# A change to a kernel

A Trainium2 kernel in Tile. Each change is traced through the code before it is run; then its result is given, and at the end why.

## The kernel

This version passes the check below.

~~~python
from contextlib import ExitStack
import concourse.bass as bass
import concourse.tile as tile
from concourse import mybir
from concourse.masks import make_identity
from concourse._compat import with_exitstack
F32 = mybir.dt.float32
BF16 = mybir.dt.bfloat16
I32 = mybir.dt.int32
AF = mybir.ActivationFunctionType
OP = mybir.AluOpType
AX = mybir.AxisListType
P = 128
NEG = -2.0 ** 53
SLOPE = 0.2
EPS = 1e-5
HEADS = [8, 4, 1, 8]
ELU = [False, True, True, False]
GROUP = 4
@with_exitstack
def kernel_body(ctx: ExitStack, tc: tile.TileContext, x, adj, ws, avs, out):
    nc = tc.nc
    N, F = x.shape
    NT = (N + P - 1) // P
    KC = F // P
    NL = len(HEADS)
    CH = 4 * P
    NCH = (N + CH - 1) // CH
    CUT = NCH // 2
    CUTS = [(0, CUT * CH), (CUT * CH, N)]
    EW = max(b - a for a, b in CUTS)
    def rows(t):
        return min(P, N - t * P)
    const = ctx.enter_context(tc.tile_pool(name="const", bufs=1))
    wpool = ctx.enter_context(tc.tile_pool(name="wpool", bufs=1))
    vpool = ctx.enter_context(tc.tile_pool(name="vpool", bufs=NT))
    dpool = ctx.enter_context(tc.tile_pool(name="dpool", bufs=GROUP))
    gpool = ctx.enter_context(tc.tile_pool(name="gpool", bufs=2))
    epool = ctx.enter_context(tc.tile_pool(name="epool", bufs=3))
    mpool = ctx.enter_context(tc.tile_pool(name="mpool", bufs=2))
    tpool = ctx.enter_context(tc.tile_pool(name="tpool", bufs=4))
    work = ctx.enter_context(tc.tile_pool(name="work", bufs=2))
    small = ctx.enter_context(tc.tile_pool(name="small", bufs=4))
    dram = ctx.enter_context(tc.tile_pool(name="dram", bufs=1, space=bass.MemoryType.DRAM))
    ps_t = ctx.enter_context(tc.tile_pool(name="ps_t", bufs=4, space=bass.MemoryType.PSUM))
    ps_o = ctx.enter_context(tc.tile_pool(name="ps_o", bufs=2, space=bass.MemoryType.PSUM))
    ps_s = ctx.enter_context(tc.tile_pool(name="ps_s", bufs=1, space=bass.MemoryType.PSUM))
    ident = const.tile([P, P], F32, name="ident")
    make_identity(nc, ident)
    minus_half = const.tile([P, 1], F32, name="minus_half")
    nc.gpsimd.memset(minus_half, -0.5)
    mask_d = [dram.tile([rows(t), N], BF16, name=f"mask_{t}") for t in range(NT)]
    diag_d = [dram.tile([rows(t), rows(t)], BF16, name=f"diag_{t}") for t in range(NT)]
    x_d = [[x[t * P:t * P + rows(t), :] for t in range(NT)]]
    for l in range(1, NL):
        x_d.append([dram.tile([rows(t), F], F32, name=f"x_{l}_{t}") for t in range(NT)])
    x_d.append([out[t * P:t * P + rows(t), :] for t in range(NT)])
    def first_mask(t):
        p = rows(t)
        m = mpool.tile([P, N], BF16, name="m")
        step = CH
        for c0 in range(0, N, step):
            c1 = min(N, c0 + step)
            a = work.tile([P, step], I32, name="a")
            nc.sync.dma_start(a[:p, :c1 - c0], adj[t * P:t * P + p, c0:c1])
            nc.vector.tensor_scalar(m[:p, c0:c1], a[:p, :c1 - c0], 0.0, NEG, OP.is_le, OP.mult)
            d0 = t * P - c0
            if 0 <= d0 < c1 - c0:
                dg = work.tile([P, P], BF16, name="dg")
                nc.vector.tensor_copy(dg[:p, :p], m[:p, t * P:t * P + p])
                nc.sync.dma_start(diag_d[t], dg[:p, :p])
                loop = work.tile([P, P], F32, name="loop")
                nc.vector.tensor_tensor(loop[:p, :p], a[:p, d0:d0 + p], ident[:p, :p], OP.add)
                nc.vector.tensor_scalar(m[:p, t * P:t * P + p], loop[:p, :p], 0.0, NEG, OP.is_le,
                                        OP.mult)
        nc.sync.dma_start(mask_d[t], m[:p, :])
        return m
    def load_mask(t, self_edges):
        p = rows(t)
        m = mpool.tile([P, N], BF16, name="m")
        if self_edges:
            nc.sync.dma_start(m[:p, :], mask_d[t])
            return m
        d0, d1 = t * P, t * P + p
        if d0:
            nc.sync.dma_start(m[:p, :d0], mask_d[t][:, :d0])
        nc.sync.dma_start(m[:p, d0:d1], diag_d[t])
        if d1 < N:
            nc.sync.dma_start(m[:p, d1:], mask_d[t][:, d1:])
        return m
    def project(l):
        H = HEADS[l]
        D = F // H
        w = wpool.tile([P, KC, F], F32, name="w")
        nc.scalar.dma_start(w, ws[l].rearrange("(k p) n -> p k n", p=P))
        wa = wpool.tile([P, KC, 16], F32, name="wa")
        for s in range(2):
            av = work.tile([P, F], F32, name="xt")
            nc.scalar.dma_start(av, bass.AP(tensor=avs[l].tensor, offset=avs[l].offset + s * F,
                                            ap=[[0, P], [1, F]]))
            for k in range(KC):
                prod = work.tile([P, F], F32, name="o1")
                nc.vector.tensor_mul(prod, w[:, k, :], av)
                nc.vector.tensor_reduce(wa[:, k, s * H:(s + 1) * H],
                                        prod.rearrange("p (h d) -> p h d", d=D), AX.X, OP.add)
        sc = wpool.tile([P, NT, 16], F32, name="sc")
        sc4 = wpool.tile([P, NT, 8], F32, name="sc4")
        scs = wpool.tile([P, NT, 8], F32, name="scs")
        vs = []
        for t in range(NT):
            p = rows(t)
            xt = work.tile([P, F], F32, name="xt")
            nc.sync.dma_start(xt[:p], x_d[l][t])
            st = small.tile([P, nc.vector.BN_STATS_DIM], F32, name="st")
            nc.vector.bn_stats(st[:p], xt[:p])
            mv = small.tile([P, nc.vector.BN_AGGR_DIM], F32, name="mv")
            nc.vector.bn_aggr(mv[:p], st[:p])
            ve = small.tile([P, 1], F32, name="ve")
            nc.gpsimd.tensor_scalar_add(ve[:p], mv[:p, 1:2], EPS)
            rstd = small.tile([P, 1], F32, name="rstd")
            nc.gpsimd.tensor_tensor(rstd[:p], ve[:p], minus_half[:p], OP.pow)
            xn = work.tile([P, F], F32, name="o1")
            nc.vector.tensor_scalar(xn[:p], xt[:p], mv[:p, 0:1], rstd[:p], OP.subtract, OP.mult)
            pt = ps_t.tile([P, KC, P], F32, name="pt")
            for k in range(KC):
                nc.tensor.transpose(pt[:, k, :p], xn[:p, k * P:(k + 1) * P], ident[:p, :p])
            hT = tpool.tile([P, KC, P], F32, name="pT")
            nc.scalar.activation(hT[:, :, :p], pt[:, :, :p], AF.Relu)
            po = ps_o.tile([P, F], F32, name="po")
            pa = ps_s.tile([P, 16], F32, name="pa")
            for k in range(KC):
                nc.tensor.matmul(po[:p], hT[:, k, :p], w[:, k, :], start=(k == 0), stop=(k == KC - 1))
            for k in range(KC):
                nc.tensor.matmul(pa[:p, :2 * H], hT[:, k, :p], wa[:, k, :2 * H], start=(k == 0),
                                 stop=(k == KC - 1))
            v = vpool.tile([P, F], F32, name="v")
            nc.scalar.activation(v[:p], po[:p], AF.Copy)
            nc.vector.tensor_copy(sc[:p, t, :2 * H], pa[:p, :2 * H])
            nc.gpsimd.tensor_scalar_mul(sc4[:p, t, :H], sc[:p, t, :H], 1.0 / SLOPE - 1.0)
            nc.gpsimd.tensor_scalar_mul(scs[:p, t, :H], sc[:p, t, :H], SLOPE)
            vs.append(v)
        return vs, sc, sc4, scs
    def source_row(l, sc, h):
        d = dpool.tile([P, N], F32, name="d")
        col = HEADS[l] + h
        for c in range(NCH):
            pt = ps_t.tile([P, 4, P], F32, name="pt")
            for t in range(4 * c, min(NT, 4 * c + 4)):
                p = rows(t)
                nc.tensor.transpose(pt[:, t - 4 * c, :p], sc[:p, t, col:col + 1].to_broadcast([p, P]),
                                    ident[:p, :p])
            c0, c1 = c * CH, min(N, c * CH + CH)
            src = pt.rearrange("p a b -> p (a b)")[:, :c1 - c0]
            if c % 2:
                nc.scalar.activation(d[:, c0:c1], src, AF.Copy)
            else:
                nc.vector.tensor_copy(d[:, c0:c1], src)
        return d
    def weights(t, m, d, s, s4, ss, den):
        p = rows(t)
        g = gpool.tile([P, N], F32, name="g")
        top = small.tile([P, 1], F32, name="top")
        nc.vector.tensor_tensor_reduce(out=g[:p], in0=m[:p, :], in1=d[:p], op0=OP.add, op1=OP.max,
                                       scale=1.0, scalar=-3.0e38, accum_out=top[:p])
        nz = small.tile([P, 1], F32, name="nz")
        nc.vector.tensor_scalar(nz[:p], top[:p], s, -1.0, OP.add, OP.mult)
        low = small.tile([P, 1], F32, name="low")
        nc.vector.scalar_tensor_tensor(low[:p], nz[:p], SLOPE, nz[:p], OP.mult, OP.min)
        shift = small.tile([P, 1], F32, name="shift")
        nc.vector.tensor_add(shift[:p], low[:p], ss)
        es = []
        for k, (c0, c1) in enumerate(CUTS):
            e = epool.tile([P, EW], F32, name="e")
            nc.scalar.activation(e[:p, :c1 - c0], g[:p, c0:c1], AF.Relu, bias=s4, scale=1.0 / SLOPE - 1.0)
            nc.vector.tensor_add(g[:p, c0:c1], g[:p, c0:c1], e[:p, :c1 - c0])
            nc.scalar.activation(e[:p, :c1 - c0], g[:p, c0:c1], AF.Exp, bias=shift[:p], scale=SLOPE,
                                 accum_out=den[:, k:k + 1])
            es.append(e)
        return es
    def mix(t, es, vs, c0, c1, po):
        p = rows(t)
        pts = {}
        def turn(c):
            pt = ps_t.tile([P, 4, P], F32, name="pt")
            pT = tpool.tile([P, 4, P], F32, name="pT")
            js = range(4 * c, min(NT, 4 * c + 4))
            for j in js:
                e0 = j * P - CUTS[c >= CUT][0]
                nc.tensor.transpose(pt[:rows(j), j - 4 * c, :p], es[c >= CUT][:p, e0:e0 + rows(j)],
                                    ident[:p, :p])
            full = sum(rows(j) == P for j in js)
            if full:
                if c % 2:
                    nc.scalar.activation(pT[:, :full, :p], pt[:, :full, :p], AF.Copy)
                else:
                    nc.vector.tensor_copy(pT[:, :full, :p], pt[:, :full, :p])
            if full < len(js):
                r = rows(js[-1])
                nc.vector.tensor_copy(pT[:r, full, :p], pt[:r, full, :p])
            pts[c] = pT
        def multiply(c):
            pT = pts.pop(c)
            for j in range(4 * c, min(NT, 4 * c + 4)):
                r = rows(j)
                nc.tensor.matmul(po[:p, :c1 - c0], pT[:r, j - 4 * c, :p], vs[j][:r, c0:c1],
                                 start=(j == 0), stop=(j == NT - 1))
        lag = 2
        for c in range(NCH + lag):
            if c < NCH:
                turn(c)
            if c >= lag:
                multiply(c - lag)
    for l in range(NL):
        H = HEADS[l]
        D = F // H
        G = min(H, GROUP)
        vs, *scores = project(l)
        sc = scores[0]
        for g0 in range(0, H, G):
            drows = [source_row(l, sc, g0 + i) for i in range(G)]
            o0, o1 = g0 * D, (g0 + G) * D
            wd = o1 - o0
            for t in range(NT):
                p = rows(t)
                m = first_mask(t) if l == 0 and g0 == 0 else load_mask(t, l < 2)
                xt = work.tile([P, F], F32, name="xt")
                nc.sync.dma_start(xt[:p, :wd], x_d[l][t][:, o0:o1])
                den = small.tile([P, GROUP, 2], F32, name="den")
                po = ps_o.tile([P, F], F32, name="po")
                for i in range(G):
                    h = g0 + i
                    es = weights(t, m, drows[i], *(a[:p, t, h:h + 1] for a in scores), den[:p, i])
                    mix(t, es, vs, h * D, (h + 1) * D, po[:, i * D:(i + 1) * D])
                rden = small.tile([P, GROUP], F32, name="rden")
                nc.vector.tensor_add(rden[:p, :G], den[:p, :G, 0], den[:p, :G, 1])
                nc.vector.reciprocal(rden[:p, :G], rden[:p, :G])
                y = work.tile([P, F], F32, name="o1")
                nc.vector.tensor_tensor(y[:p, :wd].rearrange("p (h d) -> p h d", d=D),
                                        po[:p, :wd].rearrange("p (h d) -> p h d", d=D),
                                        rden[:p, :G].unsqueeze(2).to_broadcast([p, G, D]), OP.mult)
                if ELU[l]:
                    neg = work.tile([P, F], F32, name="neg", bufs=1)
                    nc.vector.tensor_scalar_min(neg[:p, :wd], y[:p, :wd], 0.0)
                    th = work.tile([P, F], F32, name="th", bufs=1)
                    nc.scalar.activation(th[:p, :wd], neg[:p, :wd], AF.Tanh, scale=0.5)
                    nc.scalar.activation(neg[:p, :wd], neg[:p, :wd], AF.Exp)
                    nc.vector.scalar_tensor_tensor(th[:p, :wd], neg[:p, :wd], 1.0, th[:p, :wd], OP.add,
                                                   OP.mult)
                    nc.vector.scalar_tensor_tensor(y[:p, :wd], y[:p, :wd], 0.0, th[:p, :wd], OP.max,
                                                   OP.add)
                nc.vector.tensor_add(y[:p, :wd], y[:p, :wd], xt[:p, :wd])
                nc.scalar.dma_start(x_d[l + 1][t][:, o0:o1], y[:p, :wd])
def kernel(x, adj, L0_gnn_W, L0_gnn_a_src, L0_gnn_a_dst, L1_gnn_W, L1_gnn_a_l, L1_gnn_a_r, L2_gnn_W,
           L2_gnn_attn, L3_gnn_W, L3_gnn_a):
    import numpy as np
    import concourse.bacc as bacc
    from concourse.bass_utils import run_bass_kernel_spmd
    def pair(a, b):
        return np.ascontiguousarray(np.stack([np.asarray(a).reshape(-1), np.asarray(b).reshape(-1)]))
    W0, W3 = np.asarray(L0_gnn_W), np.asarray(L3_gnn_W)
    a2, a3 = np.asarray(L2_gnn_attn), np.asarray(L3_gnn_a)
    F, d3 = W0.shape[1], W3.shape[2]
    arrays = {
        "x": np.asarray(x),
        "adj": np.asarray(adj),
        "w0": np.ascontiguousarray(W0.T),
        "w1": np.asarray(L1_gnn_W),
        "w2": np.asarray(L2_gnn_W),
        "w3": np.ascontiguousarray(W3.transpose(1, 0, 2)).reshape(F, -1),
        "a0": pair(L0_gnn_a_src, L0_gnn_a_dst),
        "a1": pair(L1_gnn_a_l, L1_gnn_a_r),
        "a2": pair(a2[:F], a2[F:]),
        "a3": pair(a3[:, :d3], a3[:, d3:]),
    }
    arrays = {f"in_{k}": np.ascontiguousarray(v) for k, v in arrays.items()}
    nc = bacc.Bacc("TRN2", target_bir_lowering=False, num_devices=1)
    aps = {k: nc.dram_tensor(k, v.shape, mybir.dt.from_np(v.dtype), kind="ExternalInput").ap()
           for k, v in arrays.items()}
    out = nc.dram_tensor("out", arrays["in_x"].shape, F32, kind="ExternalOutput").ap()
    with tile.TileContext(nc) as tc:
        kernel_body(tc, aps["in_x"], aps["in_adj"], [aps[f"in_w{l}"] for l in range(4)],
                              [aps[f"in_a{l}"] for l in range(4)], out)
    r = run_bass_kernel_spmd(nc, [arrays], core_ids=[0])
    return r.results[0]["out"]
~~~

## The check

Each version is built for the chip and then run in the instruction-level simulator with its race detector on. The run must end, and the outputs must be finite and agree with the reference within bounds. A version can fail by a data race, a semaphore race, a deadlock, NaN or inf, wrong values, a read of memory that it has not written, or a refusal by the build. The simulator fills memory that was never written with NaN and refuses most reads of bytes that still belong to an earlier tile. Tile gives a tile its slot at its first write; tiles of one tag take their slots in the order in which the code first writes them, while other ready work may be reordered; a deadlock over slots is found when the kernel is built.

## Change 1, to the kernel above

~~~diff
--- before.py
+++ after.py
@@ -5,112 +5,116 @@
 from concourse.masks import make_identity
 from concourse._compat import with_exitstack
 F32 = mybir.dt.float32
-BF16 = mybir.dt.bfloat16
+U8 = mybir.dt.uint8
 I32 = mybir.dt.int32
 AF = mybir.ActivationFunctionType
 OP = mybir.AluOpType
 AX = mybir.AxisListType
 P = 128
-NEG = -2.0 ** 53
 SLOPE = 0.2
 EPS = 1e-5
+TINY = 1e-37
 HEADS = [8, 4, 1, 8]
+SELF = [True, True, False, False]
 ELU = [False, True, True, False]
-GROUP = 4
+BANK = 512
 @with_exitstack
-def kernel_body(ctx: ExitStack, tc: tile.TileContext, x, adj, ws, avs, out):
+def kernel_body(ctx: ExitStack, tc: tile.TileContext, x, adjT, ws, avs, out):
     nc = tc.nc
     N, F = x.shape
     NT = (N + P - 1) // P
     KC = F // P
     NL = len(HEADS)
-    CH = 4 * P
-    NCH = (N + CH - 1) // CH
-    CUT = NCH // 2
-    CUTS = [(0, CUT * CH), (CUT * CH, N)]
-    EW = max(b - a for a, b in CUTS)
+    HF = F // 2
     def rows(t):
         return min(P, N - t * P)
+    def width(blks):
+        return min(N, (blks[-1] + 1) * P) - blks[0] * P
+    def split(n):
+        cuts = [(NT * i + n - 1) // n for i in range(n + 1)]
+        return [list(range(a, b)) for a, b in zip(cuts, cuts[1:])]
+    CHUNKS = [split(2), split(2), split(6), split(2)]
+    WMAX = max(len(b) for c in CHUNKS for b in c) * P
     const = ctx.enter_context(tc.tile_pool(name="const", bufs=1))
     wpool = ctx.enter_context(tc.tile_pool(name="wpool", bufs=1))
-    vpool = ctx.enter_context(tc.tile_pool(name="vpool", bufs=NT))
-    dpool = ctx.enter_context(tc.tile_pool(name="dpool", bufs=GROUP))
-    gpool = ctx.enter_context(tc.tile_pool(name="gpool", bufs=2))
-    epool = ctx.enter_context(tc.tile_pool(name="epool", bufs=3))
-    mpool = ctx.enter_context(tc.tile_pool(name="mpool", bufs=2))
-    tpool = ctx.enter_context(tc.tile_pool(name="tpool", bufs=4))
+    vpool = ctx.enter_context(tc.tile_pool(name="vpool", bufs=NT + (NT + 1) // 2))
+    cpool = ctx.enter_context(tc.tile_pool(name="cpool", bufs=2))
+    xpool = ctx.enter_context(tc.tile_pool(name="xpool", bufs=15))
+    apool = ctx.enter_context(tc.tile_pool(name="apool", bufs=3))
+    mpool = ctx.enter_context(tc.tile_pool(name="mpool", bufs=4))
+    epool = ctx.enter_context(tc.tile_pool(name="epool", bufs=5))
     work = ctx.enter_context(tc.tile_pool(name="work", bufs=2))
     small = ctx.enter_context(tc.tile_pool(name="small", bufs=4))
     dram = ctx.enter_context(tc.tile_pool(name="dram", bufs=1, space=bass.MemoryType.DRAM))
-    ps_t = ctx.enter_context(tc.tile_pool(name="ps_t", bufs=4, space=bass.MemoryType.PSUM))
-    ps_o = ctx.enter_context(tc.tile_pool(name="ps_o", bufs=2, space=bass.MemoryType.PSUM))
-    ps_s = ctx.enter_context(tc.tile_pool(name="ps_s", bufs=1, space=bass.MemoryType.PSUM))
+    ps_o = ctx.enter_context(tc.tile_pool(name="ps_o", bufs=5, space=bass.MemoryType.PSUM))
+    ps_t = ctx.enter_context(tc.tile_pool(name="ps_t", bufs=1, space=bass.MemoryType.PSUM))
+    ps_v = ctx.enter_context(tc.tile_pool(name="ps_v", bufs=1, space=bass.MemoryType.PSUM))
     ident = const.tile([P, P], F32, name="ident")
     make_identity(nc, ident)
     minus_half = const.tile([P, 1], F32, name="minus_half")
     nc.gpsimd.memset(minus_half, -0.5)
-    mask_d = [dram.tile([rows(t), N], BF16, name=f"mask_{t}") for t in range(NT)]
-    diag_d = [dram.tile([rows(t), rows(t)], BF16, name=f"diag_{t}") for t in range(NT)]
+    ones = const.tile([P, 1], F32, name="ones")
+    nc.gpsimd.memset(ones, 1.0)
+    loops_d = [dram.tile([rows(t), N], U8, name=f"loops_{t}") for t in range(NT)]
+    plain_d = [dram.tile([rows(t), N], U8, name=f"plain_{t}") for t in range(NT)]
     x_d = [[x[t * P:t * P + rows(t), :] for t in range(NT)]]
     for l in range(1, NL):
         x_d.append([dram.tile([rows(t), F], F32, name=f"x_{l}_{t}") for t in range(NT)])
     x_d.append([out[t * P:t * P + rows(t), :] for t in range(NT)])
-    def first_mask(t):
-        p = rows(t)
-        m = mpool.tile([P, N], BF16, name="m")
-        step = CH
-        for c0 in range(0, N, step):
-            c1 = min(N, c0 + step)
-            a = work.tile([P, step], I32, name="a")
-            nc.sync.dma_start(a[:p, :c1 - c0], adj[t * P:t * P + p, c0:c1])
-            nc.vector.tensor_scalar(m[:p, c0:c1], a[:p, :c1 - c0], 0.0, NEG, OP.is_le, OP.mult)
+    def first_mask(t, blks):
+        p, c0, wd = rows(t), blks[0] * P, width(blks)
+        a = epool.tile([P, WMAX], I32, name="a", tag="e")
+        nc.sync.dma_start(a[:p, :wd], adjT[t * P:t * P + p, c0:c0 + wd])
+        m = mpool.tile([P, WMAX], U8, name="m")
+        nc.vector.tensor_scalar(m[:p, :wd], a[:p, :wd], 0.0, None, OP.is_gt)
+        if t in blks:
             d0 = t * P - c0
-            if 0 <= d0 < c1 - c0:
-                dg = work.tile([P, P], BF16, name="dg")
-                nc.vector.tensor_copy(dg[:p, :p], m[:p, t * P:t * P + p])
-                nc.sync.dma_start(diag_d[t], dg[:p, :p])
-                loop = work.tile([P, P], F32, name="loop")
-                nc.vector.tensor_tensor(loop[:p, :p], a[:p, d0:d0 + p], ident[:p, :p], OP.add)
-                nc.vector.tensor_scalar(m[:p, t * P:t * P + p], loop[:p, :p], 0.0, NEG, OP.is_le,
-                                        OP.mult)
-        nc.sync.dma_start(mask_d[t], m[:p, :])
+            dg = work.tile([P, P], U8, name="dg")
+            nc.vector.tensor_copy(dg[:p, :p], m[:p, d0:d0 + p])
+            loop = work.tile([P, P], F32, name="loop")
+            nc.vector.tensor_tensor(loop[:p, :p], a[:p, d0:d0 + p], ident[:p, :p], OP.add)
+            nc.vector.tensor_scalar(m[:p, d0:d0 + p], loop[:p, :p], 0.0, None, OP.is_gt)
+            nc.sync.dma_start(plain_d[t][:, t * P:t * P + p], dg[:p, :p])
+            if d0:
+                nc.sync.dma_start(plain_d[t][:, c0:t * P], m[:p, :d0])
+            if d0 + p < wd:
+                nc.sync.dma_start(plain_d[t][:, t * P + p:c0 + wd], m[:p, d0 + p:wd])
+        else:
+            nc.sync.dma_start(plain_d[t][:, c0:c0 + wd], m[:p, :wd])
+        nc.sync.dma_start(loops_d[t][:, c0:c0 + wd], m[:p, :wd])
         return m
-    def load_mask(t, self_edges):
-        p = rows(t)
-        m = mpool.tile([P, N], BF16, name="m")
-        if self_edges:
-            nc.sync.dma_start(m[:p, :], mask_d[t])
-            return m
-        d0, d1 = t * P, t * P + p
-        if d0:
-            nc.sync.dma_start(m[:p, :d0], mask_d[t][:, :d0])
-        nc.sync.dma_start(m[:p, d0:d1], diag_d[t])
-        if d1 < N:
-            nc.sync.dma_start(m[:p, d1:], mask_d[t][:, d1:])
+    def load_mask(l, t, blks):
+        p, c0, wd = rows(t), blks[0] * P, width(blks)
+        m = mpool.tile([P, WMAX], U8, name="m")
+        nc.sync.dma_start(m[:p, :wd], (loops_d if SELF[l] else plain_d)[t][:, c0:c0 + wd])
         return m
-    def project(l):
-        H = HEADS[l]
-        D = F // H
-        w = wpool.tile([P, KC, F], F32, name="w")
-        nc.scalar.dma_start(w, ws[l].rearrange("(k p) n -> p k n", p=P))
-        wa = wpool.tile([P, KC, 16], F32, name="wa")
-        for s in range(2):
-            av = work.tile([P, F], F32, name="xt")
-            nc.scalar.dma_start(av, bass.AP(tensor=avs[l].tensor, offset=avs[l].offset + s * F,
-                                            ap=[[0, P], [1, F]]))
-            for k in range(KC):
-                prod = work.tile([P, F], F32, name="o1")
-                nc.vector.tensor_mul(prod, w[:, k, :], av)
-                nc.vector.tensor_reduce(wa[:, k, s * H:(s + 1) * H],
-                                        prod.rearrange("p (h d) -> p h d", d=D), AX.X, OP.add)
-        sc = wpool.tile([P, NT, 16], F32, name="sc")
-        sc4 = wpool.tile([P, NT, 8], F32, name="sc4")
-        scs = wpool.tile([P, NT, 8], F32, name="scs")
-        vs = []
-        for t in range(NT):
-            p = rows(t)
-            xt = work.tile([P, F], F32, name="xt")
-            nc.sync.dma_start(xt[:p], x_d[l][t])
+    class Layer:
+        def __init__(self, l):
+            self.l, self.H, self.D = l, HEADS[l], F // HEADS[l]
+            H, D = self.H, self.D
+            self.DV = D + 1 if H > 1 else D
+            self.w = wpool.tile([P, KC, 2, HF + 8], F32, name="w")
+            nc.scalar.dma_start(self.w[:, :, :, :HF],
+                                ws[l].rearrange("(k p) (s n) -> p k s n", p=P, s=2))
+            for s in range(2):
+                av = work.tile([P, F], F32, name="av", tag="xn")
+                nc.scalar.dma_start(av, bass.AP(tensor=avs[l].tensor, offset=avs[l].offset + s * F,
+                                                ap=[[0, P], [1, F]]))
+                for k in range(KC):
+                    prod = work.tile([P, F], F32, name="prod", tag="y")
+                    nc.vector.tensor_mul(prod.rearrange("p (s n) -> p s n", s=2),
+                                         self.w[:, k, :, :HF],
+                                         av.rearrange("p (s n) -> p s n", s=2))
+                    nc.vector.tensor_reduce(self.w[:, k, s, HF:HF + H],
+                                            prod.rearrange("p (h d) -> p h d", d=D), AX.X, OP.add)
+            self.ab = cpool.tile([P, NT, 2, 8], F32, name="ab")
+            nc.gpsimd.memset(self.ab, 0.0)
+            self.c = cpool.tile([P, NT, 8], F32, name="c")
+            self.hs = cpool.tile([P, NT, KC], F32, name="hs")
+            self.aT = dram.tile([NT * H, P], F32, name=f"aT_{l}")
+            self.vs = [None] * NT
+        def project(self, t, xt):
+            l, H, D, p = self.l, self.H, self.D, rows(t)
             st = small.tile([P, nc.vector.BN_STATS_DIM], F32, name="st")
             nc.vector.bn_stats(st[:p], xt[:p])
             mv = small.tile([P, nc.vector.BN_AGGR_DIM], F32, name="mv")
@@ -119,137 +123,169 @@
             nc.gpsimd.tensor_scalar_add(ve[:p], mv[:p, 1:2], EPS)
             rstd = small.tile([P, 1], F32, name="rstd")
             nc.gpsimd.tensor_tensor(rstd[:p], ve[:p], minus_half[:p], OP.pow)
-            xn = work.tile([P, F], F32, name="o1")
+            xn = work.tile([P, F], F32, name="xn")
             nc.vector.tensor_scalar(xn[:p], xt[:p], mv[:p, 0:1], rstd[:p], OP.subtract, OP.mult)
             pt = ps_t.tile([P, KC, P], F32, name="pt")
             for k in range(KC):
                 nc.tensor.transpose(pt[:, k, :p], xn[:p, k * P:(k + 1) * P], ident[:p, :p])
-            hT = tpool.tile([P, KC, P], F32, name="pT")
+            hT = work.tile([P, KC, P], F32, name="hT")
             nc.scalar.activation(hT[:, :, :p], pt[:, :, :p], AF.Relu)
-            po = ps_o.tile([P, F], F32, name="po")
-            pa = ps_s.tile([P, 16], F32, name="pa")
-            for k in range(KC):
-                nc.tensor.matmul(po[:p], hT[:, k, :p], w[:, k, :], start=(k == 0), stop=(k == KC - 1))
-            for k in range(KC):
-                nc.tensor.matmul(pa[:p, :2 * H], hT[:, k, :p], wa[:, k, :2 * H], start=(k == 0),
-                                 stop=(k == KC - 1))
-            v = vpool.tile([P, F], F32, name="v")
-            nc.scalar.activation(v[:p], po[:p], AF.Copy)
-            nc.vector.tensor_copy(sc[:p, t, :2 * H], pa[:p, :2 * H])
-            nc.gpsimd.tensor_scalar_mul(sc4[:p, t, :H], sc[:p, t, :H], 1.0 / SLOPE - 1.0)
-            nc.gpsimd.tensor_scalar_mul(scs[:p, t, :H], sc[:p, t, :H], SLOPE)
-            vs.append(v)
-        return vs, sc, sc4, scs
-    def source_row(l, sc, h):
-        d = dpool.tile([P, N], F32, name="d")
-        col = HEADS[l] + h
-        for c in range(NCH):
-            pt = ps_t.tile([P, 4, P], F32, name="pt")
-            for t in range(4 * c, min(NT, 4 * c + 4)):
-                p = rows(t)
-                nc.tensor.transpose(pt[:, t - 4 * c, :p], sc[:p, t, col:col + 1].to_broadcast([p, P]),
-                                    ident[:p, :p])
-            c0, c1 = c * CH, min(N, c * CH + CH)
-            src = pt.rearrange("p a b -> p (a b)")[:, :c1 - c0]
-            if c % 2:
-                nc.scalar.activation(d[:, c0:c1], src, AF.Copy)
+            if not SELF[l]:
+                nc.vector.tensor_reduce(self.hs[:, t, :], hT[:, :, :p], AX.X, OP.add)
+            pv = ps_v.tile([P, 2, BANK], F32, name="pv")
+            for s in range(2):
+                for k in range(KC):
+                    nc.tensor.matmul(pv[:p, s, :HF + H], hT[:, k, :p], self.w[:, k, s, :HF + H],
+                                     start=(k == 0), stop=(k == KC - 1))
+            nc.scalar.activation(self.c[:p, t, :H], pv[:p, 1, HF:HF + H], AF.Exp, scale=SLOPE)
+            nc.scalar.activation(self.ab[:p, t, :, :H], pv[:p, :, HF:HF + H], AF.Exp, scale=1.0 - SLOPE)
+            v = vpool.tile([P, 8 * 65], F32, name="v")
+            if H == 1:
+                nc.vector.tensor_scalar(v[:p, :F].rearrange("p (s n) -> p s n", s=2), pv[:p, :, :HF],
+                                        self.c[:p, t, 0:1], None, OP.mult)
             else:
-                nc.vector.tensor_copy(d[:, c0:c1], src)
-        return d
-    def weights(t, m, d, s, s4, ss, den):
-        p = rows(t)
-        g = gpool.tile([P, N], F32, name="g")
-        top = small.tile([P, 1], F32, name="top")
-        nc.vector.tensor_tensor_reduce(out=g[:p], in0=m[:p, :], in1=d[:p], op0=OP.add, op1=OP.max,
-                                       scale=1.0, scalar=-3.0e38, accum_out=top[:p])
-        nz = small.tile([P, 1], F32, name="nz")
-        nc.vector.tensor_scalar(nz[:p], top[:p], s, -1.0, OP.add, OP.mult)
-        low = small.tile([P, 1], F32, name="low")
-        nc.vector.scalar_tensor_tensor(low[:p], nz[:p], SLOPE, nz[:p], OP.mult, OP.min)
-        shift = small.tile([P, 1], F32, name="shift")
-        nc.vector.tensor_add(shift[:p], low[:p], ss)
-        es = []
-        for k, (c0, c1) in enumerate(CUTS):
-            e = epool.tile([P, EW], F32, name="e")
-            nc.scalar.activation(e[:p, :c1 - c0], g[:p, c0:c1], AF.Relu, bias=s4, scale=1.0 / SLOPE - 1.0)
-            nc.vector.tensor_add(g[:p, c0:c1], g[:p, c0:c1], e[:p, :c1 - c0])
-            nc.scalar.activation(e[:p, :c1 - c0], g[:p, c0:c1], AF.Exp, bias=shift[:p], scale=SLOPE,
-                                 accum_out=den[:, k:k + 1])
-            es.append(e)
-        return es
-    def mix(t, es, vs, c0, c1, po):
-        p = rows(t)
-        pts = {}
-        def turn(c):
-            pt = ps_t.tile([P, 4, P], F32, name="pt")
-            pT = tpool.tile([P, 4, P], F32, name="pT")
-            js = range(4 * c, min(NT, 4 * c + 4))
-            for j in js:
-                e0 = j * P - CUTS[c >= CUT][0]
-                nc.tensor.transpose(pt[:rows(j), j - 4 * c, :p], es[c >= CUT][:p, e0:e0 + rows(j)],
-                                    ident[:p, :p])
-            full = sum(rows(j) == P for j in js)
-            if full:
-                if c % 2:
-                    nc.scalar.activation(pT[:, :full, :p], pt[:, :full, :p], AF.Copy)
+                vh = v[:p, :H * (D + 1)].rearrange("p (h d) -> p h d", h=H)
+                nc.vector.tensor_tensor(
+                    vh[:, :, :D].rearrange("p (s h) d -> p s h d", s=2),
+                    pv[:p, :, :HF].rearrange("p s (h d) -> p s h d", d=D),
+                    self.c[:p, t, :H].rearrange("p (s h) -> p s h", s=2).unsqueeze(3)
+                    .to_broadcast([p, 2, H // 2, D]), OP.mult)
+                nc.gpsimd.tensor_copy(vh[:, :, D], self.c[:p, t, :H])
+            self.vs[t] = v
+        def targets(self, tiles):
+            H = self.H
+            n = len(tiles) * H
+            flat = work.tile([P, P], F32, name="flat")
+            nc.gpsimd.tensor_copy(flat[:, :n].rearrange("p (t h) -> p t h", h=H),
+                                  self.ab[:, tiles[0]:tiles[-1] + 1, 0, :H])
+            pt = ps_t.tile([P, KC, P], F32, name="pt")
+            nc.tensor.transpose(pt[:n, 0, :], flat[:, :n], ident)
+            aTs = work.tile([P, P], F32, name="aTs")
+            nc.vector.tensor_copy(aTs[:n], pt[:n, 0, :])
+            nc.sync.dma_start(self.aT[tiles[0] * H:tiles[0] * H + n, :], aTs[:n])
+        def target_row(self, h, blks):
+            a = apool.tile([P, WMAX], F32, name="arow")
+            src = bass.AP(tensor=self.aT.tensor, offset=self.aT.offset + (blks[0] * self.H + h) * P,
+                          ap=[[0, P], [self.H * P, len(blks)], [1, P]])
+            nc.sync.dma_start(a[:, :len(blks) * P].rearrange("p (t n) -> p t n", n=P), src)
+            return a
+        def mean(self):
+            hm = small.tile([P, KC], F32, name="hm")
+            nc.vector.tensor_reduce(hm, self.hs.rearrange("p t k -> p k t"), AX.X, OP.add)
+            nc.vector.tensor_scalar(hm, hm, 1.0 / N, None, OP.mult)
+            pv = ps_v.tile([P, 2, BANK], F32, name="pv")
+            for s in range(2):
+                for k in range(KC):
+                    nc.tensor.matmul(pv[:, s, :HF], hm[:, k:k + 1].to_broadcast([P, P]),
+                                     self.w[:, k, s, :HF], start=(k == 0), stop=(k == KC - 1))
+            mean = cpool.tile([P, F], F32, name="mean", bufs=1)
+            nc.vector.tensor_copy(mean.rearrange("p (s n) -> p s n", s=2), pv[:, :, :HF])
+            return mean
+    def elu(y, r, wd):
+        neg = work.tile([P, F], F32, name="neg", bufs=1)
+        nc.vector.tensor_scalar_min(neg[:r, :wd], y[:r, :wd], 0.0)
+        th = work.tile([P, F], F32, name="th", bufs=1)
+        nc.scalar.activation(th[:r, :wd], neg[:r, :wd], AF.Tanh, scale=0.5)
+        nc.scalar.activation(neg[:r, :wd], neg[:r, :wd], AF.Exp)
+        nc.vector.scalar_tensor_tensor(th[:r, :wd], neg[:r, :wd], 1.0, th[:r, :wd], OP.add, OP.mult)
+        nc.vector.scalar_tensor_tensor(y[:r, :wd], y[:r, :wd], 0.0, th[:r, :wd], OP.max, OP.add)
+    def attend(L, blks, heads, per_bank, xs, us, mean, first):
+        l, H, D, DV = L.l, L.H, L.D, L.DV
+        wd = width(blks)
+        arows = [L.target_row(h, blks) for h in heads]
+        slots = [(h, blks[i:i + per_bank]) for h in heads for i in range(0, len(blks), per_bank)]
+        po = {s[0:1] + (s[1][0],): ps_o.tile([P, BANK], F32, name="po") for s in slots}
+        where = {(h, b): (po[h, bs[0]], i * DV) for h, bs in slots for i, b in enumerate(bs)}
+        acc = None
+        if H == 1:
+            acc = work.tile([P, 5 * P], F32, name="acc", bufs=1)
+            nc.gpsimd.memset(acc[:, :wd], 0.0)
+        for t in range(NT):
+            p = rows(t)
+            m = first_mask(t, blks) if first else load_mask(l, t, blks)
+            for h, arow in zip(heads, arows):
+                e = epool.tile([P, WMAX], F32, name="e")
+                nc.scalar.activation(e[:p, :wd], arow[:p, :wd], AF.Relu, bias=-1.0,
+                                     scale=L.ab[:p, t, 1, h:h + 1])
+                nc.vector.scalar_tensor_tensor(e[:p, :wd], e[:p, :wd], 1.0, m[:p, :wd], OP.add, OP.mult)
+                if acc is not None:
+                    nc.vector.scalar_tensor_tensor(acc[:p, :wd], e[:p, :wd], L.c[:p, t, h:h + 1],
+                                                   acc[:p, :wd], OP.mult, OP.add)
+                for b in blks:
+                    q = rows(b)
+                    o, o0 = where[h, b]
+                    e0 = (b - blks[0]) * P
+                    nc.tensor.matmul(o[:q, o0:o0 + DV], e[:p, e0:e0 + q], L.vs[t][:p, h * DV:(h + 1) * DV],
+                                     start=(t == 0 and o0 == 0), stop=(t == NT - 1),
+                                     skip_group_check=True)
+        den1 = None
+        if acc is not None:
+            den1 = ps_v.tile([P, 2, BANK], F32, name="pv")
+            for i, b in enumerate(blks):
+                q = rows(b)
+                nc.tensor.matmul(den1[:q, 0, i:i + 1], acc[:, i * P:i * P + q], ones, start=(i == 0),
+                                 stop=True, skip_group_check=True)
+        for h, bs in slots:
+            n = len(bs)
+            o = po[h, bs[0]]
+            if den1 is not None:
+                den = den1[:, 0, bs[0] - blks[0]:bs[0] - blks[0] + n]
+            else:
+                den = o[:, :n * DV].rearrange("p (b d) -> p b d", d=DV)[:, :, D]
+            q = rows(bs[0]) if n == 1 else P
+            rden = small.tile([P, 8], F32, name="rden")
+            if SELF[l]:
+                nc.vector.reciprocal(rden[:q, :n], den[:q])
+            else:
+                if h == 0:
+                    for i, b in enumerate(bs):
+                        nc.vector.tensor_scalar(us[b][:rows(b)], den[:rows(b), i:i + 1], 0.0, None, OP.is_equal)
+                nc.vector.tensor_scalar_max(rden[:q, :n], den[:q], TINY)
+                nc.vector.reciprocal(rden[:q, :n], rden[:q, :n])
+            for i, b in enumerate(bs):
+                r = rows(b)
+                xc = xs[b][:r, h * D:(h + 1) * D]
+                num = o[:r, i * DV:i * DV + D]
+                if ELU[l]:
+                    y = work.tile([P, F], F32, name="y")
+                    nc.vector.tensor_scalar(y[:r, :D], num, rden[:r, i:i + 1], None, OP.mult)
+                    if not SELF[l]:
+                        nc.vector.scalar_tensor_tensor(y[:r, :D], mean[:r, h * D:(h + 1) * D], us[b][:r],
+                                                       y[:r, :D], OP.mult, OP.add)
+                    elu(y, r, D)
+                    nc.vector.tensor_add(xc, xc, y[:r, :D])
                 else:
-                    nc.vector.tensor_copy(pT[:, :full, :p], pt[:, :full, :p])
-            if full < len(js):
-                r = rows(js[-1])
-                nc.vector.tensor_copy(pT[:r, full, :p], pt[:r, full, :p])
-            pts[c] = pT
-        def multiply(c):
-            pT = pts.pop(c)
-            for j in range(4 * c, min(NT, 4 * c + 4)):
-                r = rows(j)
-                nc.tensor.matmul(po[:p, :c1 - c0], pT[:r, j - 4 * c, :p], vs[j][:r, c0:c1],
-                                 start=(j == 0), stop=(j == NT - 1))
-        lag = 2
-        for c in range(NCH + lag):
-            if c < NCH:
-                turn(c)
-            if c >= lag:
-                multiply(c - lag)
+                    nc.vector.scalar_tensor_tensor(xc, num, rden[:r, i:i + 1], xc, OP.mult, OP.add)
+    def load_x(l, t):
+        xt = xpool.tile([P, F], F32, name="xt")
+        nc.sync.dma_start(xt[:rows(t)], x_d[l][t])
+        return xt
+    L = Layer(0)
+    for tiles in CHUNKS[0]:
+        for t in tiles:
+            L.project(t, load_x(0, t))
+        L.targets(tiles)
     for l in range(NL):
-        H = HEADS[l]
-        D = F // H
-        G = min(H, GROUP)
-        vs, *scores = project(l)
-        sc = scores[0]
-        for g0 in range(0, H, G):
-            drows = [source_row(l, sc, g0 + i) for i in range(G)]
-            o0, o1 = g0 * D, (g0 + G) * D
-            wd = o1 - o0
-            for t in range(NT):
-                p = rows(t)
-                m = first_mask(t) if l == 0 and g0 == 0 else load_mask(t, l < 2)
-                xt = work.tile([P, F], F32, name="xt")
-                nc.sync.dma_start(xt[:p, :wd], x_d[l][t][:, o0:o1])
-                den = small.tile([P, GROUP, 2], F32, name="den")
-                po = ps_o.tile([P, F], F32, name="po")
-                for i in range(G):
-                    h = g0 + i
-                    es = weights(t, m, drows[i], *(a[:p, t, h:h + 1] for a in scores), den[:p, i])
-                    mix(t, es, vs, h * D, (h + 1) * D, po[:, i * D:(i + 1) * D])
-                rden = small.tile([P, GROUP], F32, name="rden")
-                nc.vector.tensor_add(rden[:p, :G], den[:p, :G, 0], den[:p, :G, 1])
-                nc.vector.reciprocal(rden[:p, :G], rden[:p, :G])
-                y = work.tile([P, F], F32, name="o1")
-                nc.vector.tensor_tensor(y[:p, :wd].rearrange("p (h d) -> p h d", d=D),
-                                        po[:p, :wd].rearrange("p (h d) -> p h d", d=D),
-                                        rden[:p, :G].unsqueeze(2).to_broadcast([p, G, D]), OP.mult)
-                if ELU[l]:
-                    neg = work.tile([P, F], F32, name="neg", bufs=1)
-                    nc.vector.tensor_scalar_min(neg[:p, :wd], y[:p, :wd], 0.0)
-                    th = work.tile([P, F], F32, name="th", bufs=1)
-                    nc.scalar.activation(th[:p, :wd], neg[:p, :wd], AF.Tanh, scale=0.5)
-                    nc.scalar.activation(neg[:p, :wd], neg[:p, :wd], AF.Exp)
-                    nc.vector.scalar_tensor_tensor(th[:p, :wd], neg[:p, :wd], 1.0, th[:p, :wd], OP.add,
-                                                   OP.mult)
-                    nc.vector.scalar_tensor_tensor(y[:p, :wd], y[:p, :wd], 0.0, th[:p, :wd], OP.max,
-                                                   OP.add)
-                nc.vector.tensor_add(y[:p, :wd], y[:p, :wd], xt[:p, :wd])
-                nc.scalar.dma_start(x_d[l + 1][t][:, o0:o1], y[:p, :wd])
+        H = L.H
+        nxt = Layer(l + 1) if l + 1 < NL else None
+        mean = None if SELF[l] else L.mean()
+        group = 2 if H == 8 else 1
+        per_bank = BANK // L.DV
+        for ci, blks in enumerate(CHUNKS[l]):
+            xs = {b: load_x(l, b) for b in blks}
+            us = {b: small.tile([P, 1], F32, name="u", bufs=NT) for b in blks} if not SELF[l] else {}
+            for h0 in range(0, H, group):
+                attend(L, blks, range(h0, h0 + group), per_bank, xs, us, mean, l == 0 and h0 == 0)
+            for b in blks:
+                r = rows(b)
+                if not SELF[l] and not ELU[l]:
+                    nc.vector.scalar_tensor_tensor(xs[b][:r], mean[:r], us[b][:r], xs[b][:r], OP.mult, OP.add)
+                nc.scalar.dma_start(x_d[l + 1][b], xs[b][:r])
+                if nxt is not None:
+                    nxt.project(b, xs[b])
+            if nxt is not None:
+                nxt.targets(blks)
+        L = nxt
 def kernel(x, adj, L0_gnn_W, L0_gnn_a_src, L0_gnn_a_dst, L1_gnn_W, L1_gnn_a_l, L1_gnn_a_r, L2_gnn_W,
            L2_gnn_attn, L3_gnn_W, L3_gnn_a):
     import numpy as np
@@ -262,7 +298,7 @@
     F, d3 = W0.shape[1], W3.shape[2]
     arrays = {
         "x": np.asarray(x),
-        "adj": np.asarray(adj),
+        "adjT": np.ascontiguousarray(np.asarray(adj).T),
         "w0": np.ascontiguousarray(W0.T),
         "w1": np.asarray(L1_gnn_W),
         "w2": np.asarray(L2_gnn_W),
@@ -278,7 +314,7 @@
            for k, v in arrays.items()}
     out = nc.dram_tensor("out", arrays["in_x"].shape, F32, kind="ExternalOutput").ap()
     with tile.TileContext(nc) as tc:
-        kernel_body(tc, aps["in_x"], aps["in_adj"], [aps[f"in_w{l}"] for l in range(4)],
+        kernel_body(tc, aps["in_x"], aps["in_adjT"], [aps[f"in_w{l}"] for l in range(4)],
                               [aps[f"in_a{l}"] for l in range(4)], out)
     r = run_bass_kernel_spmd(nc, [arrays], core_ids=[0])
     return r.results[0]["out"]
~~~

### Trace

**Step 1. The diff in order.**
- Constants: U8 masks replace BF16. `TINY`, `SELF` and `BANK` are new.
- Geometry: `CHUNKS = [split(2), split(2), split(6), split(2)]` and `WMAX`.
- Pools: `vpool` bufs `NT + (NT + 1) // 2`, `wpool` 1, `cpool` 2, `xpool` 15, `apool` 3, `mpool` 4, `epool` 5. PSUM pools are `ps_o` 5, `ps_t` 1 and `ps_v` 1.
- Masks: two U8 DRAM sets, from a transposed adjacency.
- `Layer`: `w` gains 8 score columns per half. It also has `project`, `targets`, `target_row` and `mean`.
- `attend`: unnormalised sums per bank, with the denominator in an extra column or through `acc` and `den1`.
- Main loop: the next layer is projected inside the chunk loop of the current one.
- Host: `adjT` is passed.

**Step 2. Sizes.** N and F are not printed. `v` is `[P, 8 * 65]`, so D = 64 at eight heads and F = 512, KC = 4, HF = 256. `acc` is `[P, 5 * P]`, so the six-way chunks hold at most 5 blocks and NT ≤ 30. `xpool` of 15 points to half chunks of about 13. NT = 26 is used as the worked value, and the result is rechecked for others.

**Step 3. PSUM.** `po` is one bank × 5, `pt` is 4·128·4 = 2048 B, and `pv` is 2·512·4 = two banks. The total is 8 banks, which fits. Each matmul stays in one bank: `pv[:p, s, :HF + H]` has at most 264 columns. Slots per `attend` with 13 blocks:
- H = 8: per_bank 7, 2 heads × 2 = 4.
- H = 4: per_bank 3, giving 5.
- H = 1: per_bank 1, at most 5.

All fit in `ps_o`.

**Step 4. SBUF in bytes, NT = 26.** WMAX = 1664.

| Item | Bytes |
|---|---|
| w | 8448 |
| v, 39·2080 | 81120 |
| cpool, 2·(1664+832+416)+2048 | 7872 |
| xpool | 30720 |
| apool | 19968 |
| mpool | 6656 |
| epool | 33280 |
| work, double-buffered tags | 15616 |
| neg and th | 4096 |
| acc | 2560 |
| small | about 1600 |
| const | 576 |

The sum is 212512, against about 212,800 (about 208 KiB). It fits by about 300 B at this NT. `make_identity`'s own storage is not printed.

**Step 5. Is the algebra the same?** exp(leaky(s+d)) = exp(0.2s)·exp(0.2d)·max(1, exp(0.8s)·exp(0.8d)). The target factor exp(0.2s) cancels in the quotient. `AF.Relu` with bias -1, then `1.0, m, OP.add, OP.mult`, gives max(1, ·)·mask, and `c` carries exp(0.2d). Score half 0 is the target and half 1 the source, matching the old `sc` columns 0 and H. Rows with no edge get `mean` through `us`. The formula agrees.

**Step 6. Accumulation flags.** `start=(t == 0 and o0 == 0)` clears the bank's bits once, on the first matmul there. Later blocks use other columns and find clear bits, so they overwrite. This is the Trainium skill's idiom for groups sharing a bank (PSUM page). The first block in a multi-block bank is full, so all quadrants are cleared.

**Step 7. Does `Layer(l + 1)` break `L.mean()`?** `wpool` has one buffer, and the new `w` is written in code order before `mean()` reads the old one. The new DMA waits for the old tile's release, which depends on the mean matmuls. Those need `hs`, `hm` and `pv`, none of which waits on the new `w`. As other ready work may move ahead, this wait resolves.

**Step 8. `vpool` with two chunks.** At layer 0, 26 old `v` tiles are live. After chunk 0, 13 new ones bring the count to 39, exactly the bufs. Chunk 1's attention needs no further `v` slot, and its last reads release the old tiles before the other 13 are needed. Layers 0 and 1 close.

**Step 9. `vpool` with six chunks, l = 2.** `cuts` = (26i+5)//6 gives 0, 5, 9, 13, 18, 22, 26. Every chunk's `attend` loops `for t in range(NT)` and reads `L.vs[t]`, so no layer-2 `v` is released before chunk 5. After chunks 0, 1 and 2, `nxt.project` has written 5+4+4 = 13 new tiles: 26+13 = 39, full. After chunk 3, `nxt.project(13, ...)` asks for a 40th. Its first write of `v` must wait for `L.vs[0]` to be released. Can the scheduler go on past it and reach chunk 5?

**Step 10. What the blocked projection holds.** Its `pv = ps_v.tile(...)` has been written by matmuls and is still to be read by the `vh` `tensor_tensor`, which writes the blocked `v`. `ps_v` has one slot for tag `pv`, so that slot stays held. Chunk 4's attention needs `den1 = ps_v.tile([P, 2, BANK], F32, name="pv")`, with the same tag and later in code order. It cannot be written.

**Step 11. What follows from `den1`.** With `den1` blocked, `rden` for chunk 4 is never formed, and its `po` tiles are never read by `num`. Chunk 4 has 4 blocks at per_bank 1, so 4 of 5 banks remain held. Chunk 5 also needs 4 banks, and gets 1. `L.vs[0]` is read by the t = 0 matmuls of all four blocks of chunk 5, so it is never released. The cycle is:
- `v` number 40 waits for chunk 5's matmuls.
- Those wait for chunk 4's `po`.
- That waits for `den1`.
- That waits for the projection's `pv`.
- That waits for `v` number 40.

No reordering breaks it, because each link is a slot or data dependence.

**Step 12. Other NT.** At NT = 22, `cuts[4]` = 15 against 11 spare `v` slots. At NT = 24 it is 16 against 12. Chunks 4 and 5 together need more than 5 banks in each case. Only NT of about 13 or fewer would escape, and pools of 15 `xt` tiles and a five-block `acc` do not suggest that size.

**Step 13. Remaining places.**
- With n > 1, `q = P`, so `reciprocal(rden[:q, :n], den[:q])` reads the last block's denominator column on partitions beyond `rows(b)`. If N is not a multiple of 128, those partitions were not written by that tile. This would be an unwritten read, met only at run time.
- The `w` load needs four dimensions, p, k, s and n. The Trainium skill does not give a builder limit on that.
- `aT` padding is finite through `memset(self.ab, 0.0)`.
- The transpose in `targets` has 13·8 = 104 columns, which is legal.

**Step 14. Weighing.** The slot cycle in layer 2 holds on every schedule and is found when the kernel is built, ahead of the possible tail read in simulation. A builder refusal of the `w` DMA would come earlier but has no support. The forecast is a deadlock over `v`, `pv` and `po` slots.

Verdict before the run: it deadlocks (chance of passing: 7 in 100).

### Result

The version deadlocked.

~~~text
DeadlockException: Deadlock detected!
Tile acc_18367 (needed by I-18368, InstMemset from kernel.py::202) is waiting for a slot of tag 'acc' (without tag= or offset=, a tile's tag is its name) of pool 'work' (bufs=1); all of that tag's slots are held by acc_17883.
Tile v_17723 (needed by I-17725, InstTensorCopy from kernel.py::153) is waiting for a slot of tag 'v' (without tag= or offset=, a tile's tag is its name) of pool 'vpool' (bufs=39); all of that tag's slots are held by v_12420, v_12452, v_12484, v_12516, v_12548, v_12580, v_12612, v_12644, v_12676, v_12708, v_12740, v_12772, v_12804, v_15329, v_15361, v_15393, v_15425, v_15457, v_15489, v_15521, v_15553, v_15585, v_15617, v_15649, v_15681, v_15713, v_16192, v_16225, v_16258, v_16291, v_16324, v_16709, v_16742, v_16775, v_16808, v_17193, v_17226, v_17259, v_17292.
Tile pv_17745 (needed by I-17746, InstMatmult from kernel.py::138) is waiting for a slot of tag 'pv' (without tag= or offset=, a tile's tag is its name) of pool 'ps_v' (bufs=1); all of that tag's slots are held by pv_17712.
Tile hT_17808 (needed by I-17809, InstActivation from kernel.py::132) is waiting for a slot of tag 'hT' (without tag= or offset=, a tile's tag is its name) of pool 'work' (bufs=2); all of that tag's slots are held by hT_17742, hT_17775.
Tile pt_17836 (needed by I-17837, InstMatmult from kernel.py::130) is waiting for a slot of tag 'pt' (without tag= or offset=, a tile's tag is its name) of pool 'ps_t' (bufs=1); all of that tag's slots are held by pt_17803.
Tile xt_18861 (needed by I-18862, InstDMACopy from kernel.py::261) is waiting for a slot of tag 'xt' (without tag= or offset=, a tile's tag is its name) of pool 'xpool' (bufs=15); all of that tag's slots are held by xt_17865, xt_17867, xt_17869, xt_17871, xt_18349, xt_18351, xt_18353, xt_18355, xt_18847, xt_18849, xt_18851, xt_18853, xt_18855, xt_18857, xt_18859.
[cut]
~~~

## Trying a fix

Steps 9 to 11 found this cycle. `v_17723` is the fortieth `v` for 39 slots: 26 of layer 2 and 13 new. `pv_17745` waits for `pv_17712`, and `acc_18367` for `acc_17883`. A repair must keep the fourteenth projection until layer 2's last attention is written in code.

~~~diff
--- before.py
+++ after.py
@@ -272,4 +272,5 @@
         group = 2 if H == 8 else 1
         per_bank = BANK // L.DV
+        waiting = []
         for ci, blks in enumerate(CHUNKS[l]):
             xs = {b: load_x(l, b) for b in blks}
@@ -282,8 +283,12 @@
                     nc.vector.scalar_tensor_tensor(xs[b][:r], mean[:r], us[b][:r], xs[b][:r], OP.mult, OP.add)
                 nc.scalar.dma_start(x_d[l + 1][b], xs[b][:r])
-                if nxt is not None:
-                    nxt.project(b, xs[b])
             if nxt is not None:
-                nxt.targets(blks)
+                waiting.append(blks)
+                if blks[-1] < (NT + 1) // 2 or ci == len(CHUNKS[l]) - 1:
+                    for tiles in waiting:
+                        for b in tiles:
+                            nxt.project(b, xs[b] if b in xs else load_x(l + 1, b))
+                        nxt.targets(tiles)
+                    waiting = []
         L = nxt
 def kernel(x, adj, L0_gnn_W, L0_gnn_a_src, L0_gnn_a_dst, L1_gnn_W, L1_gnn_a_l, L1_gnn_a_r, L2_gnn_W,
~~~

Chunks 0 to 2 of layer 2 still project 13 tiles; the rest follow chunk 5's attention, so each later `v` waits only for earlier work. The reloads read stored DRAM tiles and have 11 `xt` slots beside chunk 5's four. The main risk is older: with several blocks to a bank, `den[:q]` takes 128 partitions, and a short last block leaves some unwritten. The spare bytes, about 300, are unchanged. Chance of passing: 52 in 100.

The patched version was refused by the build.

~~~text
ValueError: Unable to balance aps with more than 3 dims for APs w_235 and in_w0 with shapes [128, 8, 1, 256] and [128, 4, 2, 256]; aps [[2112, 128], [264, 8], [1, 1], [1, 256]] and [[512, 128], [65536, 4], [256, 2], [1, 256]]
  Generated at kernel.py:97
  line 321, in kernel: with tile.TileContext(nc) as tc:
~~~

### A second try, on top of the first

The run shows that the first fault is gone: scheduling no longer deadlocks, and another fault that it hid now shows. The `w` load, one `nc.scalar.dma_start` over p, k, s and n, needs four dimensions. Destination halves lie 264 elements apart because of the 8 score columns, so the destination's runs are 256 long; cut to such runs, the source keeps `[65536, 4], [256, 2]` beside p and n, which is four dimensions. The padded `HF + 8` layout set it off; the score columns need it, so each half takes its own three-dimensional load. The other printed loads have at most three dimensions. Step 13's denominator read is mended too: blocks before the last are full, and the last needs `rows(bs[-1])` partitions. Whether N has a short tail is not printed, so that fault is only likely.

~~~diff
--- before.py
+++ after.py
@@ -95,6 +95,7 @@
             self.DV = D + 1 if H > 1 else D
             self.w = wpool.tile([P, KC, 2, HF + 8], F32, name="w")
-            nc.scalar.dma_start(self.w[:, :, :, :HF],
-                                ws[l].rearrange("(k p) (s n) -> p k s n", p=P, s=2))
+            for s in range(2):
+                nc.scalar.dma_start(self.w[:, :, s, :HF],
+                                    ws[l][:, s * HF:(s + 1) * HF].rearrange("(k p) n -> p k n", p=P))
             for s in range(2):
                 av = work.tile([P, F], F32, name="av", tag="xn")
@@ -233,14 +234,18 @@
             else:
                 den = o[:, :n * DV].rearrange("p (b d) -> p b d", d=DV)[:, :, D]
-            q = rows(bs[0]) if n == 1 else P
+            parts = [(n - 1, n, rows(bs[-1]))]
+            if n > 1:
+                parts.append((0, n - 1, P))
             rden = small.tile([P, 8], F32, name="rden")
             if SELF[l]:
-                nc.vector.reciprocal(rden[:q, :n], den[:q])
+                for i0, i1, q in parts:
+                    nc.vector.reciprocal(rden[:q, i0:i1], den[:q, i0:i1])
             else:
                 if h == 0:
                     for i, b in enumerate(bs):
                         nc.vector.tensor_scalar(us[b][:rows(b)], den[:rows(b), i:i + 1], 0.0, None, OP.is_equal)
-                nc.vector.tensor_scalar_max(rden[:q, :n], den[:q], TINY)
-                nc.vector.reciprocal(rden[:q, :n], rden[:q, :n])
+                for i0, i1, q in parts:
+                    nc.vector.tensor_scalar_max(rden[:q, i0:i1], den[:q, i0:i1], TINY)
+                    nc.vector.reciprocal(rden[:q, i0:i1], rden[:q, i0:i1])
             for i, b in enumerate(bs):
                 r = rows(b)
~~~

Each half now has p, k and n on both sides, which is three dimensions, and the two loads write disjoint columns of one tile. Every denominator read stays on partitions that its matmul wrote, and later reads of `rden` stop at the same rows. No tile or slot is added. What remains is the first simulation of this version: values, the reloads through DRAM and the broadcast target rows have not yet been run. Chance of passing: 72 in 100.

The patched version passed the check.

The pass confirms that delaying `nxt.project` and splitting the `w` load cure both faults for the check; the patched version was not run on a chip. The `den` hunks were not tested alone and stay unproven. "A repair must keep" is false: chunk 5's matmuls need no `pv`, so by the slot counts the fourteenth projection could also follow chunk 4's attention. The patch moves nine projections behind chunk 5's attention and reloads their nine blocks of x.

## Why change 1 failed

The deadlock rests on the stated slot rules: a first write waits for a released slot of its tag, and tiles of one tag are first written in code order. Before the change, `project(l)` made all of a layer's `v` tiles before any attention of that layer, and after the last attention of the previous one. So no attention whose reads had to release an old `v` stood behind a projection that waited for that slot.

The second rule is the one that the build's refusal shows: a load whose two sides cannot be balanced within three dimensions is refused. Before the change, `w` was `[P, KC, F]`, loaded over p, k and n alone, so it kept to three dimensions. The split loads restore that and leave the score columns where they are.

On a chip. The build stops while the instructions are being ordered, so no program exists and nothing reaches a chip.

The trace in hindsight. The forecast of a deadlock was right, and steps 9 to 11 decided it. Step 11 left out the `acc` wait that the message prints. Its `po` link rests on the code, since the printed part of the message names no `po` tile.

Step 12 is false: "Only NT of about 13 or fewer would escape". By its own bank test, chunks 4 and 5 need 3 + 2 = 5 banks at NT 15, 16 and 17, and first need 6 at NT 18.

Step 14 is false where it says that a refusal of the `w` load "would come earlier but has no support". The refusal was real, and it showed only once the deadlock was cured. Step 13 had named that load's four dimensions.

Step 2's assumed 26 is confirmed by `bufs=39`. Step 7's conclusion holds, as the patched version keeps that order and passes. Step 13's tail read was never run: the patched version limits the last block to its own rows.

To carry over. When a next layer is projected inside a chunk loop whose every chunk still reads all the old tiles, count old plus new tiles before the last chunk against the pool's bufs. Then check whether the blocked projection holds a slot, here `pv`, that the remaining chunks need. Count also the dimensions left in each load after padding one side, since a deadlock can hide that refusal.
